# A change to a kernel

A Trainium2 kernel in raw Bass. Each change is traced through the code before it is run; then its result is given, and at the end why.

## The inputs

From the reference program:

~~~python
kernel_name = 'mk_xattn_ffn_d2_seqx_r4_9f5bfe'
~~~

The reference program's inputs, by name, type and shape:

~~~text
x: float32 [8, 256, 512]
ctx_2048: float32 [8, 256, 512]
mask_SxS2_bc0: bool [256, 256]
mask_BxS2_bk0: bool [8, 256]
L0_xattn_Wq: float32 [512, 512]
L0_xattn_bq: float32 [512]
L0_xattn_Wk: float32 [128, 512]
L0_xattn_bk: float32 [128]
L0_xattn_Wv: float32 [128, 512]
L0_xattn_bv: float32 [128]
L0_xattn_Wo: float32 [512, 512]
L0_xattn_bo: float32 [512]
L0_ffn_w1: float32 [1365, 512]
L0_ffn_w3: float32 [1365, 512]
L0_ffn_w2: float32 [512, 1365]
L1_ffn_router_w: float32 [32, 512]
L1_ffn_gate_w: float32 [32, 192, 512]
L1_ffn_up_w: float32 [32, 192, 512]
L1_ffn_down_w: float32 [32, 512, 192]
~~~

## The kernel

This version passes the check below. Parts that the changes do not touch are left out, as marked.

~~~python
from contextlib import ExitStack
import numpy as np
import concourse.bass as bass
from concourse import mybir
F32 = mybir.dt.float32
F16 = mybir.dt.float16
I32 = mybir.dt.int32
U32 = mybir.dt.uint32
U8 = mybir.dt.uint8
ALU = mybir.AluOpType
ACT = mybir.ActivationFunctionType
AX = mybir.AxisListType
P = 128
BATCH, SEQ, DM = 8, 256, 512
TOKENS = BATCH * SEQ
TT = SEQ // P
FT = DM // P
HEADS, GROUPS, HD = 32, 8, 16
HPG = HEADS // GROUPS
KVW = GROUPS * HD
HIDDEN = int(2 * DM * 4 / 3)
HT = -(-HIDDEN // P)
HPAD = HT * P
HPAIRS = -(-HT // 2)
EXPERTS, INTER, TOPK = 32, 192, 4
TILES = TOKENS // P
BS = 256
NBLK = TOKENS * TOPK // BS + EXPERTS - 1
SLOTS = NBLK * BS
EPS = 1e-5
MASKED = -60000.0
LEAST = -3.0e38
ROW_PAD = 4 * HD
ROW_MAX = ROW_PAD + 1
ROWS_A = ROW_MAX
ROWS_B = ROW_MAX + 3
G_SCALE = 1.0 / 64.0
P_SCALE = 256.0
HI, LO = 0, 1
PASSES = ((HI, HI), (LO, HI), (HI, LO))
LEFT_LOW_LAST = ((HI, HI), (HI, LO), (LO, HI))
def pair_width(hp):
    return min(2, HT - 2 * hp) * SEQ
def pick(view, n):
    if isinstance(n, int):
        return view[n]
    names = " ".join("bcde"[:len(view.shape) - 2])
    return view[bass.ds(n, 1)].rearrange(f"o a {names} -> (o a) {names}")
def early(n):
    return isinstance(n, int) and n < 2
def pipeline(eng, first, second, third):
    first(0, 0)
    first(1, 1)
    second(0, 0)
    first(2, 0)
    second(1, 1)
    third(0, 0)
    with eng.Fori(1, NBLK // 2) as i:
        for u in range(2):
            n = 2 * i + u
            first(n + 1, 1 - u)
            second(n, u)
            third(n - 1, 1 - u)
    second(NBLK - 1, 0)
    third(NBLK - 2, 1)
    third(NBLK - 1, 0)
def build(nc, x_d, ctx_d, ctxT_d, mq_d, mk_d, pad_d, wq_d, bq_d, wk_d, bk_d, wv_d, bv_d, wo_d, bo_d,
          w1_d, w3_d, w2_d, rw_d, gu_d, da_d, db_d, out_d):
    def dram(name, shape, dt):
        return nc.dram_tensor(name, shape, dt, kind="Internal").ap()
# ... lines 71 to 79 left out
    with ctx:
        def sb(name, shape, dt, scope=ctx):
            return scope.enter_context(nc.sbuf_tensor(name, shape, dt))
        def sem(name):
            return ctx.enter_context(nc.semaphore(name))
        bank = ctx.enter_context(nc.psum_tensor("bank", [P, 8, 512], F32))
# ... lines 86 to 98 left out
def dense_layers(nc, dense, sb, sem, bank, ident, ident16, ones16, route_w, route_e,
# ... lines 100 to 102 left out
    def t(name, shape, dt, scope=dense):
        return sb(name, shape, dt, scope)
# ... lines 105 to 194 left out
    S_SCALE = float(np.float32(1.0) / np.sqrt(np.float32(DM)))
    LN2, LN3, LN4 = range(3)
    T_ATTN_OUT, T_FFN, T_ROUTER = range(3)
    UNITS_B, UNITS_A = 16, 32
    A_IN_UP = {2: (1, 1, 1, 1), 3: (1, 1, 1, 1), 4: (1, 2, 1, 2), 5: (2, 2)}
    A_IN_DOWN = ((1, 3, 5, 7, 9), (1, 3, 5, 7, 9), (1, 3, 6, 9), ())
    A_UP = sum(sum(n) for n in A_IN_UP.values())
    assert A_UP + sum(len(run) for run in A_IN_DOWN) == UNITS_A
    EARLY_B = 3
    DVE_FRONT_STEPS, DVE_BACK_STEPS = 8, 42
    def a_in_up(hp, product):
        here = A_IN_UP.get(hp, (0, 0, 0, 0))
        first = sum(sum(n) for h, n in A_IN_UP.items() if h < hp) + sum(here[:product])
        return range(first, first + here[product])
    class Chain:
        def __init__(self, eng, sem_, per, b):
            self.eng, self.sem, self.per, self.b, self.n = eng, sem_, per, b, 0
        def then(self, ins, alone=False):
            self.n += 1
            ins.then_inc(self.sem, 1)
            if alone:
                wait_apart(self.eng, self.sem, self.b * self.per + self.n)
            else:
                self.eng.wait_ge(self.sem, self.b * self.per + self.n)
        def end(self):
            assert self.n == self.per, self.n
    def wait_apart(dve, semaphore, value):
        dve.wait_ge(semaphore, value)
        dve.memset(nothing[:, 0:1], 0.0)
    def all_steps(eng, front, step):
        front(0)
        with eng.Fori(0, BATCH - 1) as b:
            step(b, True)
        step(BATCH - 1, False)
# ... lines 229 to 231 left out
        def sp_wait(semaphore, value):
            value = sp.snap(value)
            sp.wait_ge(s["started"], 1)
            sp.wait_ge(semaphore, value)
        def rows(dram, b):
            return pick(dram.rearrange("(b t p) c -> b p t c", b=BATCH, p=P), b)
        def load_x(b):
            sp.dma_start(xin[:], pick(x_d, b).rearrange("(t p) d -> p t d", p=P)).then_inc(s["x_loaded"], 16)
        def load_ctx(b):
            sp.dma_start(ctx_raw[:], pick(ctx_d, b).rearrange("(t p) d -> p t d", p=P)).then_inc(s["ctx_loaded"], 16)
        def load_ctxT(b):
            sp.dma_start(ctxT_raw[:], pick(ctxT_d, b).rearrange("(t p) k -> p t k", p=P)
                         ).then_inc(s["ctxT_loaded"], 16)
# ... lines 245 to 263 left out
        def stack_maxima(c):
            sp.wait_ge(s["m_split"], c + 1)
            sp.dma_start(m_dram.rearrange("i h q -> h i q"), m16[:]).then_inc(s["m_stored"], 16)
            sp.wait_ge(s["m_stored"], c * 16 + 16)
            for tt in range(TT):
                sp.dma_start(q_stack[ROW_MAX:ROW_MAX + 3, :, tt * P:(tt + 1) * P],
                             m_dram[:, tt * HEADS:(tt + 1) * HEADS, :]).then_inc(s["m_stacked"], 16)
        def front(c):
            stack_keys_queries(c)
            sp.wait_ge(s["ctxT_lo"], c + 1)
            load_ctxT(c + 1)
            sp.wait_ge(s["biased"], c + 1)
            sp.wait_ge(s["xf_ready"], 2 * c + 2)
            load_x(c + 1)
            stack_maxima(c)
# ... lines 279 to 309 left out
    def _(pool):
        def context_low(c):
            pool.wait_ge(s["ctxT_hi"], c + 1)
            pool.tensor_tensor(ctxT16[:, LO], ctxT_raw[:], ctxT16[:, HI], ALU.subtract).then_inc(s["ctxT_lo"], 1)
        def deviations(asked, given, var_eps, rstd, first):
            for tt in range(TT):
                pool.wait_ge(s[asked], first + tt + 1)
                pool.tensor_tensor(rstd[:, tt:tt + 1], var_eps[:, tt:tt + 1], neg_half[:, 0:1],
                                   ALU.pow).then_inc(s[given], 1)
        def add_bias(c):
            pool.tensor_tensor(xres[:], xin[:], bo_row[:].unsqueeze(1).to_broadcast([P, TT, DM]),
                               ALU.add).then_inc(s["biased"], 1)
        def front(c):
            context_low(c)
            deviations("f_stats", "f_rstd", var_epsf, rstdf, c * TT)
            add_bias(c)
        def step(b, front_too):
            def inverse_deviation(ln):
                deviations("stats_ready", "rstd_ready", var_eps, rstd, b * 3 * TT + ln * TT)
# ... lines 329 to 331 left out
            pool.wait_ge(s["ctx_hi"], b + 1)
            pool.tensor_tensor(ctx16[:, LO], ctx_raw[:], ctx16[:, HI], ALU.subtract).then_inc(s["ctx_lo"], 1)
            inverse_deviation(LN2)
            if front_too:
                add_bias(b + 1)
            for hp in range(HPAIRS):
                w = pair_width(hp)
                pool.wait_ge(s["g_hi"], b * HPAIRS + hp + 1)
                pool.tensor_tensor(g16[:, LO, 2 * hp:2 * hp + w // SEQ, :].rearrange("p h n -> p (h n)"),
                                   g32[:, hp % 2, 0:w],
                                   g16[:, HI, 2 * hp:2 * hp + w // SEQ, :].rearrange("p h n -> p (h n)"),
                                   ALU.subtract).then_inc(s["g_lo"], 1)
            for ln in (LN3, LN4):
                inverse_deviation(ln)
                for tt in range(TT):
                    n = TT * (ln - LN3) + tt + 1
                    pool.wait_ge(s["rows_hi"], b * 4 + n)
                    pool.tensor_tensor(xs16[:, tt, LO], xn[:, tt], xs16[:, tt, HI],
                                       ALU.subtract).then_inc(s["rows_lo"], 1)
                if ln == LN3:
                    for et in range(FT):
                        pool.wait_ge(s["p_hi"], b * FT + et + 1)
                        pool.tensor_tensor(p16[:, LO, et], p32[:, et], p16[:, HI, et],
                                           ALU.subtract).then_inc(s["p_lo"], 1)
        pool.wait_ge(s["started"], 1)
        all_steps(pool, front, step)
    @block.scalar
    def _(act):
        def front_high(c):
            for i in range(2):
                act.wait_ge(s["f_transposed"], c * 2 + i + 1)
                act.copy(xTf16[:, HI, 2 * i:2 * i + 2, :].rearrange("p t n -> p (t n)"),
                         bank[:, 5 - i, :]).then_inc(s["f_hi"], 1)
        def queries_high(c, hts):
            for ht in hts:
                act.wait_ge(s["q_ready"], c * FT + ht // 2 * 2 + 2)
                act.activation(q16[:, HI, ht], bank[:, 5 - ht // 2, (ht % 2) * SEQ:(ht % 2 + 1) * SEQ],
                               ACT.Identity, bias=bq_col[:, ht:ht + 1]).then_inc(s["q_hi"], 1)
        def exponentials(b, u):
            if u >= 8:
                act.wait_ge(s["pv_done"], b * 4 + (u - 8) // 4 + 1)
            act.wait_ge(s["b_ready"], b * UNITS_B + u + 1)
            act.activation(probs[:, u % 8], bank[:, 2 * (u % 3):2 * (u % 3) + 2, :].rearrange("p a n -> p (a n)"),
                           ACT.Exp, scale=1.0 / 4.0).then_inc(s["exp_done"], 1)
        def front(c):
            front_high(c)
            queries_high(c, range(FT))
            for u in range(EARLY_B):
                exponentials(c, u)
        def step(b, front_too):
            def high_part(which, first_bank):
                for i in range(2):
                    act.wait_ge(s["transposed"], b * 6 + 2 * which + i + 1)
                    act.copy(xT16[:, HI, 2 * i:2 * i + 2, :].rearrange("p t n -> p (t n)"),
                             bank[:, first_bank + i, :]).then_inc(s["hi_ready"], 1)
# ... lines 387 to 413 left out
            def rows_high(ln):
                for tt in range(TT):
                    act.wait_ge(s["xn_ready"], b * 6 + 2 * ln + tt + 1)
                    act.copy(xs16[:, tt, HI], xn[:, tt]).then_inc(s["rows_hi"], 1)
# ... lines 418 to 440 left out
    def _(pe):
        def three(out, left, right, n, passes=(0, 1, 2), order=PASSES):
            for j in passes:
                lp, rp = order[j]
                for i in range(n):
                    last = pe.matmul(out, left(lp, i), right(rp, i), start=(i == 0 and j == 0),
                                     stop=(i == n - 1 and j == 2))
            return last
        def turn(src, banks, signal, before=()):
            for ft in range(FT):
                if ft == 2:
                    for semaphore, value in before:
                        pe.wait_ge(semaphore, value)
                for tt in range(TT):
                    last = pe.transpose(
                        bank[:, banks[ft // 2], (ft % 2) * SEQ + tt * P:(ft % 2) * SEQ + (tt + 1) * P],
                        src[:, tt, ft * P:(ft + 1) * P], ident[:])
                if ft % 2 == 1:
                    last.then_inc(s[signal], 1)
        def keys_values(c):
            pe.wait_ge(s["ctxT_hi"], c + 1)
            pe.wait_ge(s["ctxT_lo"], c + 1)
            three(bank[0:KVW, 4, 0:SEQ], lambda p, i: wk16[:, p, i, :], lambda p, i: ctxT16[:, p, i, :],
                  FT)
            for kt in range(TT):
                last = three(bank[:, 4, SEQ + kt * KVW:SEQ + (kt + 1) * KVW],
                             lambda p, i: ctxT16[:, p, i, kt * P:(kt + 1) * P],
                             lambda p, i: wv16[:, p, i, :], FT)
            last.then_inc(s["v_ready"], 1)
        def turn_front(c):
            pe.wait_ge(s["xf_ready"], c * 2 + 2)
            turn(xnf, (5, 4), "f_transposed", before=((s["k_split"], c + 1), (s["v_placed"], c + 1)))
        def queries(c, hts):
            pe.wait_ge(s["f_lo"], c * 2 + 2)
            for ht in hts:
                three(bank[:, 5 - ht // 2, (ht % 2) * SEQ:(ht % 2 + 1) * SEQ],
                      lambda p, i: wq16[:, p, i, ht * P:(ht + 1) * P],
                      lambda p, i: xTf16[:, p, i, :], FT).then_inc(s["q_ready"], 1)
        def stacked(c):
            pe.wait_ge(s["k_stacked"], c * 80 + 80)
            pe.wait_ge(s["q_stacked"], c * 64 + 64)
        def scores_a(c, units):
            for u in units:
                g, half, qt = u // 4, u // 2 % 2, u % 2
                if u >= 2:
                    pe.wait_ge(s["a_reduced"], c * UNITS_A + u - 1)
                for r in range(2):
                    h = HPG * g + 2 * half + r
                    last = pe.matmul(bank[:, 6 + u % 2, r * SEQ:(r + 1) * SEQ],
                                     q_stack[0:ROWS_A, h, qt * P:(qt + 1) * P],
                                     k_stack[0:ROWS_A, g, :], start=True, stop=True)
                last.then_inc(s["a_ready"], 1)
        def turn_maxima(c):
            pe.wait_ge(s["a_reduced"], c * UNITS_A + UNITS_A)
            pe.transpose(bank[:, 6, 0:P], row_max[:].rearrange("p t h -> p (t h)"),
                         ident[:]).then_inc(s["m_turned"], 1)
# ... lines 497 to 510 left out
        def early_b(b, units):
            if units[0] == 0:
                pe.wait_ge(s["m_stacked"], b * 32 + 32)
            for u in units:
                scores_b(b, u)
        def front(c):
            keys_values(c)
            turn_front(c)
            queries(c, range(FT))
            stacked(c)
            scores_a(c, range(UNITS_A))
            turn_maxima(c)
            early_b(c, range(EARLY_B))
        def step(b, front_too):
            c = b + 1
            def pv(quartet):
                gg, kt = quartet // 2, quartet % 2
                pe.wait_ge(s["exp_done"], b * UNITS_B + 4 * quartet + 4)
                if quartet == 2:
                    pe.wait_ge(s["raw_kept"], b * 2 + 1)
                for half in range(2):
                    for j in range(4):
                        last = pe.matmul(bank[32 * j:32 * j + 32, 6 + half, :], v_ones[:, kt, 4 * gg + j, :],
                                         probs[:, 4 * (quartet % 2) + j, half * 512:(half + 1) * 512],
                                         start=(kt == 0), stop=(kt == TT - 1), tile_position=(0, 32 * j))
                last.then_inc(s["pv_done"], 1)
# ... lines 537 to 570 left out
            for hp in range(HPAIRS):
# ... lines 572 to 575 left out
                for which, (w, signal) in enumerate(((w1t, "up1_ready"), (w3t, "up3_ready"))):
                    alike = pair_width(hp) // SEQ
                    for a in range(alike):
                        h0 = (2 * hp + a) * P
                        for part in (HI, LO):
                            if hp == 0 and part == LO:
                                pe.wait_ge(s["lo_ready"], b * 6 + 4)
                            for ft in range(FT):
                                last = pe.matmul(bank[:, 2 * (hp % 2) + which, a * SEQ:(a + 1) * SEQ],
                                                 w[:, ft, h0:h0 + P], xT16[:, part, ft, :],
                                                 start=(ft == 0 and part == HI), stop=(ft == FT - 1 and part == LO))
                        if a == alike - 1:
                            last.then_inc(s[signal], 1)
# ... lines 589 to 591 left out
            for part, ready in ((HI, "g_hi"), (LO, "g_lo")):
                for tt in range(TT):
                    for ht in range(HT):
                        if tt == 0:
                            pe.wait_ge(s[ready], b * HPAIRS + ht // 2 + 1)
                        last = pe.matmul(bank[:, 4 + tt, :], g16[:, part, ht, tt * P:(tt + 1) * P], w2t[:, ht, :],
                                         start=(ht == 0 and part == HI), stop=(ht == HT - 1 and part == LO))
                        if part == LO and ht == HT - 1:
                            last.then_inc(s["down_ready"], 1)
                        if front_too and ht in A_IN_DOWN[TT * part + tt]:
                            scores_a(c, range(unit, unit + 1))
                            unit += 1
# ... lines 604 to 606 left out
            for tt in range(TT):
                pe.wait_ge(s["rows_hi"], b * 4 + tt + 1)
                for et in range(FT):
                    for part in (HI, LO):
                        pe.matmul(bank[:, et, :], ctx16[:, part, tt, et * P:(et + 1) * P], xs16[:, tt, HI, :],
                                  start=(tt == 0 and part == HI), stop=False)
            pe.wait_ge(s["rows_lo"], b * 4 + 2)
            for et in range(FT):
# ... lines 615 to 618 left out
            for et in range(FT):
                pe.wait_ge(s["p_hi"], b * FT + et + 1)
                for tt in range(TT):
                    for part in (HI, LO):
                        pe.matmul(bank[:, 4 + tt, :], ctxT_kept[:, part, et, tt * P:(tt + 1) * P],
                                  p16[:, HI, et, :], start=(et == 0 and part == HI), stop=False)
            pe.wait_ge(s["p_lo"], b * FT + FT)
            for tt in range(TT):
# ... lines 627 to 643 left out
    def _(dve):
        def context_high(c):
            dve.wait_ge(s["ctxT_loaded"], c * 16 + 16)
            dve.tensor_copy(ctxT16[:, HI], ctxT_raw[:]).then_inc(s["ctxT_hi"], 1)
        def normalise(dst, src, tt, stats, moments, var_eps, rstd, asked, given, n, steps):
            steps.then(dve.bn_stats(stats[:, tt], src[:, tt]), alone=True)
            steps.then(dve.bn_aggr(moments[:, tt], stats[:, tt]))
            dve.tensor_scalar(var_eps[:, tt:tt + 1], moments[:, tt, 1:2], EPS, None, ALU.add).then_inc(s[asked], 1)
            dve.wait_ge(s[given], n + 1)
            return dve.tensor_scalar(dst[:, tt], src[:, tt], moments[:, tt, 0:1], rstd[:, tt:tt + 1],
                                     ALU.subtract, ALU.mult)
        def front_norm(c, steps):
            dve.wait_ge(s["x_loaded"], c * 16 + 16)
            for tt in range(TT):
                normalise(xnf, xin, tt, statsf, momentsf, var_epsf, rstdf, "f_stats", "f_rstd", c * TT + tt,
                          steps).then_inc(s["xf_ready"], 1)
        def place_keys_values(c, steps):
            dve.wait_ge(s["v_ready"], c + 1)
            steps.then(dve.tensor_scalar(k16[:, HI], bank[0:KVW, 4, 0:SEQ], bk_col[:, 0:1], None, ALU.add))
            dve.scalar_tensor_tensor(out=k16[:, LO], in0=bank[0:KVW, 4, 0:SEQ], scalar=bk_col[:, 0:1],
                                     in1=k16[:, HI], op0=ALU.add, op1=ALU.subtract).then_inc(s["k_split"], 1)
            for kt in range(TT):
                ins = dve.tensor_tensor(v_ones[:, kt, :, 0:HD],
                                        bank[:, 4, SEQ + kt * KVW:SEQ + (kt + 1) * KVW].rearrange(
                                            "p (g d) -> p g d", d=HD),
                                        bv_row[:].rearrange("p (g d) -> p g d", d=HD), ALU.add)
            ins.then_inc(s["v_placed"], 1)
        def front_low(c):
            for i in range(2):
                dve.wait_ge(s["f_hi"], c * 2 + i + 1)
                dve.tensor_tensor(xTf16[:, LO, 2 * i:2 * i + 2, :].rearrange("p t n -> p (t n)"),
                                  bank[:, 5 - i, :],
                                  xTf16[:, HI, 2 * i:2 * i + 2, :].rearrange("p t n -> p (t n)"),
                                  ALU.subtract).then_inc(s["f_lo"], 1)
        def queries_low(c, hts):
            for ht in hts:
                dve.wait_ge(s["q_hi"], c * FT + ht // 2 * 2 + 2)
                dve.scalar_tensor_tensor(out=q16[:, LO, ht],
                                         in0=bank[:, 5 - ht // 2, (ht % 2) * SEQ:(ht % 2 + 1) * SEQ],
                                         scalar=bq_col[:, ht:ht + 1], in1=q16[:, HI, ht], op0=ALU.add,
                                         op1=ALU.subtract).then_inc(s["q_split"], 1)
        def reduce_a(c, units):
            for u in units:
                g, half, qt = u // 4, u // 2 % 2, u % 2
                h = HPG * g + 2 * half
                dve.wait_ge(s["a_ready"], c * UNITS_A + u + 1)
                dve.memset(reduce_started[:, u % 2:u % 2 + 1], 0.0)
                for r in range(2):
                    last = dve.tensor_tensor_reduce(
                        out=biased_scores[:, 2 * (u % 2) + r], in0=bank[:, 6 + u % 2, r * SEQ:(r + 1) * SEQ],
                        in1=mask_q[:, qt, :], scale=1.0, scalar=LEAST, op0=ALU.add, op1=ALU.max,
                        accum_out=row_max[:, qt, h + r:h + r + 1])
                last.then_inc(s["a_reduced"], 1)
        def split_maxima(c, steps):
            dve.wait_ge(s["m_turned"], c + 1)
            turned = bank[0:TT * HEADS, 6, 0:P]
            steps.then(dve.tensor_scalar(m16[:, 0], turned, -1.0, None, ALU.mult))
            steps.then(dve.scalar_tensor_tensor(out=m_rest[:], in0=turned, scalar=-1.0, in1=m16[:, 0],
                                                op0=ALU.mult, op1=ALU.subtract))
            steps.then(dve.tensor_copy(m16[:, 1], m_rest[:]))
            dve.tensor_tensor(m16[:, 2], m_rest[:], m16[:, 1], ALU.subtract).then_inc(s["m_split"], 1)
        def front(c):
            steps = Chain(dve, s["front_step"], DVE_FRONT_STEPS, c)
            context_high(c)
            front_norm(c, steps)
            place_keys_values(c, steps)
            front_low(c)
            queries_low(c, range(FT))
            reduce_a(c, range(UNITS_A))
            split_maxima(c, steps)
            steps.end()
        def step(b, front_too):
# ... lines 716 to 718 left out
            def add_and_norm(ln, add):
                for tt in range(TT):
                    steps.then(add(tt))
                    normalise(xn, res, tt, stats, moments, var_eps, rstd, "stats_ready", "rstd_ready",
                              b * 3 * TT + ln * TT + tt, steps).then_inc(s["xn_ready"], 1)
            def low_part(which, first_bank):
                for i in range(2):
                    dve.wait_ge(s["hi_ready"], b * 6 + 2 * which + i + 1)
                    dve.tensor_tensor(xT16[:, LO, 2 * i:2 * i + 2, :].rearrange("p t n -> p (t n)"),
                                      bank[:, first_bank + i, :],
                                      xT16[:, HI, 2 * i:2 * i + 2, :].rearrange("p t n -> p (t n)"),
                                      ALU.subtract).then_inc(s["lo_ready"], 1)
            steps.then(dve.tensor_copy(ctxT_kept[:], ctxT16[:]))
            if front_too:
# ... lines 733 to 754 left out
            def add_attention(tt):
                dve.wait_ge(s["wo_ready"], b * 2 + tt + 1)
                return dve.tensor_tensor(res[:, tt], bank[:, tt, :], xres[:, tt], ALU.add)
# ... lines 758 to 781 left out
            def add_ffn(tt):
                dve.wait_ge(s["down_ready"], b * 2 + tt + 1)
                return dve.scalar_tensor_tensor(out=res[:, tt], in0=bank[:, 4 + tt, :], scalar=ffn_scale[:, 0:1],
                                                in1=res[:, tt], op0=ALU.mult, op1=ALU.add)
# ... lines 786 to 799 left out
            def add_channels(tt):
                dve.wait_ge(s["ch_ready"], b * 2 + tt + 1)
                return dve.scalar_tensor_tensor(out=res[:, tt], in0=bank[:, 4 + tt, :], scalar=1.0 / P_SCALE,
                                                in1=res[:, tt], op0=ALU.mult, op1=ALU.add)
# ... lines 804 to 820 left out
            dve.wait_ge(s["rows_lo"], b * 4 + 4)
            dve.tensor_copy(route_e[:, bass.ds(b * TT, TT), :], idx8[:, :, 0:TOPK])
            dve.tensor_tensor(route_w[:, bass.ds(b * TT, TT), :], top8[:, :, 0:TOPK],
                              top_inv[:].unsqueeze(2).to_broadcast([P, TT, TOPK]), ALU.mult)
            steps.end()
# ... lines 826 to 829 left out
def prepare(nc, scope, sb, sem, bank, ident, ident16, ones16, wq16, wk16, wv16, wo16, rw16, w1t, w3t, w2t,
# ... lines 831 to 834 left out
    def t(name, shape, dt):
        return sb(name, shape, dt, scope)
    split = [(wk_d, wk16, KVW), (wv_d, wv16, KVW), (wq_d, wq16, DM), (wo_d, wo16, DM), (rw_d, rw16, EXPERTS)]
    raw = [t(f"raw{i}", [P, FT, n], F32) for i, (_, _, n) in enumerate(split)]
    w1_raw = t("w1_raw", [P, FT, HIDDEN], F32)
    w3_raw = t("w3_raw", [P, FT, HIDDEN], F32)
# ... lines 841 to 859 left out
    TAIL = HIDDEN - (HT - 1) * P
    with nc.Block() as block:
        @block.sync
        def _(sp):
            sp.dma_start(w1_raw[:], w1_d).then_inc(ternary_loaded[0], 16)
            sp.dma_start(w3_raw[:], w3_d).then_inc(ternary_loaded[1], 16)
            sp.wait_ge(w2_zeroed, 1)
            sp.dma_start(w2_raw[:, 0:HT - 1, :],
                         w2_d[0:(HT - 1) * P].rearrange("(t p) d -> p t d", p=P)).then_inc(ternary_loaded[2], 16)
            sp.dma_start(w2_raw[0:TAIL, HT - 1, :], w2_d[(HT - 1) * P:HIDDEN]).then_inc(ternary_loaded[2], 16)
            for i, (src, _, _) in enumerate(split):
                sp.dma_start(raw[i][:], src).then_inc(ws_loaded, 16)
            sp.wait_ge(pad_made, 1)
            sp.dma_start(padbias_dram, pad16[:]).then_inc(pad_stored, 16)
            sp.wait_ge(pad_stored, 16)
        @block.scalar
        def _(act):
            for i, w in enumerate((w1_raw, w3_raw, w2_raw)):
                act.wait_ge(ternary_loaded[i], 32 if i == 2 else 16)
                flat = w[:].rearrange("p t n -> p (t n)")
                n = flat.shape[1] // FT
                for part in range(FT):
                    if i or part:
                        act.wait_ge(magnitudes_made, i * FT + part)
                    act.activation(magnitudes[:, 0:n], flat[:, part * n:(part + 1) * n], ACT.Abs,
                                   accum_out=part_sums[:, i, part:part + 1]).then_inc(magnitudes_made, 1)
            act.wait_ge(ws_loaded, 16 * len(split))
            for i, (_, dst, _) in enumerate(split):
                act.copy(dst[:, HI], raw[i][:]).then_inc(w_hi, 1)
        @block.gpsimd
        def _(pool):
# ... lines 891 to 901 left out
            for m in (ident, ident16):
                pool.affine_select(out=m[:], in_=m[:], compare_op=ALU.not_equal, fill=1.0, base=0,
                                   pattern=[[-1, P]], channel_multiplier=1).then_inc(pool_made, 1)
            for i, (_, dst, _) in enumerate(split):
                pool.wait_ge(w_hi, i + 1)
                pool.tensor_tensor(dst[:, LO], raw[i][:], dst[:, HI], ALU.subtract)
        @block.tensor
        def _(pe):
            pe.wait_ge(ones_made, 1)
            for i in range(3):
                pe.wait_ge(magnitudes_made, (i + 1) * FT)
                pe.matmul(bank[:, i, 0:FT], ones32[:], part_sums[:, i, :], start=True,
                          stop=True).then_inc(totals_made, 1)
        @block.vector
        def _(dve):
            count = [0]
            def step(ins):
                count[0] += 1
                ins.then_inc(pre_step, 1)
                dve.wait_ge(pre_step, count[0])
# ... lines 922 to 931 left out
            flat = [w1_raw[:].rearrange("p t n -> p (t n)"), w3_raw[:].rearrange("p t n -> p (t n)"),
                    w2_raw[:].rearrange("p t n -> p (t n)")]
            for i, (w, dst) in enumerate(((flat[0], w1t[:, :, 0:HIDDEN]), (flat[1], w3t[:, :, 0:HIDDEN]),
                                          (flat[2], w2t[:]))):
                dve.wait_ge(totals_made, i + 1)
# ... lines 937 to 943 left out
                step(dve.scalar_tensor_tensor(out=dst, in0=shaped[0], scalar=thresholds[:, i, 0:1], in1=shaped[1],
                                              op0=ALU.is_gt, op1=ALU.subtract))
            dve.tensor_scalar(half_s1[:], scales[:, 0:1], 0.5, None, ALU.mult)
            step(dve.tensor_tensor(s12[:], scales[:, 0:1], scales[:, 1:2], ALU.mult))
# ... lines 948 to 953 left out
def expert_layer(nc, scope, sb, sem, bank, ident16, ones16, route_w, route_e, gu_d, da_d, db_d, x3_dram,
                 xn_dram, y_dram, eid_dram, out_d):
    def t(name, shape, dt):
        return sb(name, shape, dt, scope)
    GU = 2 * INTER
# ... lines 959 to 962 left out
    before = t("before", [P, P], F16)
# ... lines 964 to 987 left out
    POOL_ROWS = 2
# ... lines 989 to 991 left out
    pool_nothing = t("pool_nothing", [1, 1], F32)
    index = t("index", [P, 2, TT], U32)
    xg = t("xg", [P, 2, TT, 2 * DM], F16)
    xgT = t("xgT", [P, 2, 2, FT, BS], F16)
    gu_raw = t("gu_raw", [P, 2, FT, GU], F32)
    dn_raw = t("dn_raw", [P, 2, 2, DM], F32)
    gu16 = t("gu16", [P, 2, 2, FT, GU], F16)
    dn16 = t("dn16", [P, 2, 2, 2, DM], F16)
    silu_g = t("silu_g", [P, 2, 2 * BS], F32)
    h32 = t("h32", [P, 2, 2 * BS], F32)
    h16 = t("h16", [P, 2, 2, 2 * BS], F16)
    y32 = t("y32", [P, 2, TT, DM], F32)
    NY = 16
    yg = t("yg", [P, NY, DM], F32)
    acc = t("acc", [P, TILES, DM], F32)
    names = ("iotas member_ready counted blocks_ready based slots_ready eid_ready eid_out eid_in "
             "table_ready index_set rows_ready pool_hot_made hot_made hot_used x3_loaded route_step gu_hi dn_hi gu_lo dn_lo x_turned xT_hi xT_lo gate_ready "
             "silu_done h_ready h_hi h_lo y_ready y_act y_dve added out_stored "
             "padded tri_ready ").split()
    s = {n: sem("e_" + n) for n in names}
    gu_loaded, dn_loaded, xg_loaded, y_stored = (
        [sem(f"e_{n}{u}") for u in range(2)] for n in ("gu_loaded", "dn_loaded", "xg_loaded", "y_stored"))
    y_gathered = [sem(f"e_y_gathered{i}") for i in range(NY)]
    block = scope.enter_context(nc.Block())
    @block.sync
    def _(sp):
        sp.wait_ge(s["eid_ready"], 1)
        sp.dma_start(eid_dram.rearrange("(p o) -> p o", o=1), eid_i[:]).then_inc(s["eid_out"], 16)
        sp.wait_ge(s["eid_out"], 16)
        sp.dma_start(eids[:], eid_dram.rearrange("(o p) -> o p", o=1)).then_inc(s["eid_in"], 16)
        sp.wait_ge(s["eid_in"], 16)
        sp.wait_ge(s["padded"], 1)
        def gate_up_weights(n, u):
            e = sp.value_load(eids[0:1, bass.ds(n, 1)], min_val=0, max_val=EXPERTS - 1)
            if not early(n):
                sp.wait_ge(s["gu_lo"], n - 1)
            sp.dma_start(gu_raw[:, u], gu_d[bass.ds(e, 1)].rearrange("o p t n -> (o p) t n")).then_inc(gu_loaded[u], 16)
        def down_weights(n, u):
            e = sp.value_load(eids[0:1, bass.ds(n, 1)], min_val=0, max_val=EXPERTS - 1)
            if not early(n):
                sp.wait_ge(s["dn_lo"], n - 1)
            sp.dma_start(dn_raw[:, u, 0], da_d[bass.ds(e, 1)].rearrange("o p n -> (o p) n")).then_inc(dn_loaded[u], 16)
            sp.dma_start(dn_raw[64:P, u, 1], db_d[bass.ds(e, 1)].rearrange("o p n -> (o p) n")).then_inc(dn_loaded[u], 16)
        for u in range(2):
            gate_up_weights(u, u)
            down_weights(u, u)
        sp.dma_start(acc[:], x3_dram.rearrange("(t p) c -> p t c", p=P)).then_inc(s["x3_loaded"], 16)
        with sp.Fori(1, NBLK // 2) as i:
            for u in range(2):
                gate_up_weights(2 * i + u, u)
                down_weights(2 * i + u, u)
        gate_up_weights(NBLK - 1, 0)
        down_weights(NBLK - 1, 0)
        for tile in range(TILES):
            sp.wait_ge(s["added"], TOPK * (tile + 1))
            sp.dma_start(out_d[tile * P:(tile + 1) * P], acc[:, tile]).then_inc(s["out_stored"], 16)
        sp.wait_ge(s["out_stored"], 16 * TILES)
    @block.gpsimd
    def _(pool):
        pool.memset(before[:], 1.0)
        pool.memset(starts_ends[:], 1.0).then_inc(s["iotas"], 1)
# ... lines 1053 to 1055 left out
        pool.iota(token_i[:], pattern=[[P, TILES]], base=0, channel_multiplier=1).then_inc(s["iotas"], 1)
        pool.wait_ge(s["iotas"], 1)
        pool.affine_select(out=before[:], in_=before[:], compare_op=ALU.is_gt, fill=0.0, base=0,
                           pattern=[[1, P]], channel_multiplier=-1).then_inc(s["tri_ready"], 1)
        pool.affine_select(out=starts_ends[:, 0:EXPERTS], in_=starts_ends[:, 0:EXPERTS], compare_op=ALU.is_gt,
                           fill=0.0, base=0, pattern=[[1, EXPERTS]], channel_multiplier=-1).then_inc(s["tri_ready"], 1)
        pool.affine_select(out=starts_ends[:, EXPERTS:], in_=starts_ends[:, EXPERTS:], compare_op=ALU.is_ge,
                           fill=0.0, base=0, pattern=[[1, EXPERTS]], channel_multiplier=-1).then_inc(s["tri_ready"], 1)
        def gather(n, u):
            pool.tensor_copy(index[:, u], table[:, bass.ds(TT * n, TT)]).then_inc(s["index_set"], 1)
            pool.wait_ge(s["index_set"], n + 1)
            pool.tensor_tensor(pool_nothing[:], ones16[0:1, 0:1], ones16[0:1, 0:1], ALU.add)
            for tt in range(TT):
                pool.indirect_dma_start(out=xg[:, u, tt, :], out_offset=None, in_=xn_dram,
                                        in_offset=bass.IndirectOffsetOnAxis(ap=index[:, u, tt:tt + 1], axis=0)
                                        ).then_inc(xg_loaded[u], 16)
        def split_down(n, u):
            pool.wait_ge(s["dn_hi"], n + 1)
            pool.tensor_tensor(dn16[:, u, LO], dn_raw[:, u], dn16[:, u, HI], ALU.subtract).then_inc(s["dn_lo"], 1)
        def gather_split(n, u):
            if not (isinstance(n, int) and n == NBLK - 1):
                pool.wait_ge(s["x_turned"], 2 * n + 2)
                gather(n + 2, u)
            split_down(n, u)
            pool.wait_ge(s["h_hi"], n + 1)
            pool.tensor_tensor(h16[:, u, LO], h32[:, u], h16[:, u, HI], ALU.subtract).then_inc(s["h_lo"], 1)
        pool.wait_ge(s["rows_ready"], 1)
        for c in range(0, TILES * TOPK, POOL_ROWS):
            pool.tensor_scalar(row_hot[:, c], place16[:], row_f[:, c:c + 1], None,
                               ALU.is_equal).then_inc(s["pool_hot_made"], 1)
        pool.wait_ge(s["table_ready"], 1)
        gather(0, 0)
        gather(1, 1)
        pipeline(pool, lambda n, u: None, gather_split, lambda n, u: None)
        pool.wait_ge(xg_loaded[1], 32 * (NBLK // 2 + 1))
        pool.wait_ge(y_stored[0], 16 * (NBLK // 2 + 2))
        pool.wait_ge(y_stored[1], 16 * (NBLK // 2 + 1))
        for c in range(TILES * TOPK):
            if c >= NY:
                pool.wait_ge(s["added"], c - NY + 1)
            pool.indirect_dma_start(out=yg[:, c % NY], out_offset=None, in_=y_dram,
                                    in_offset=bass.IndirectOffsetOnAxis(ap=slot_u[:, c:c + 1], axis=0)
                                    ).then_inc(y_gathered[c % NY], 16)
    @block.scalar
    def _(act):
        def split(n, u):
            act.wait_ge(gu_loaded[u], n * 8 + 16 - 8 * u)
            if not early(n):
                act.wait_ge(s["gate_ready"], n - 1)
            act.copy(gu16[:, u, HI], gu_raw[:, u]).then_inc(s["gu_hi"], 1)
            act.wait_ge(s["x_turned"], n * 2 + 1)
            act.copy(xgT[:, u, HI].rearrange("p t n -> p (t n)"), bank[:, 0, :].bitcast(F16)).then_inc(s["xT_hi"], 1)
        def gate(n, u):
            act.wait_ge(s["gate_ready"], n + 1)
            act.activation(silu_g[:, u, 0:BS], bank[:, 2 + 2 * u, 0:BS], ACT.Silu)
            act.activation(silu_g[64:P, u, BS:2 * BS], bank[0:64, 3 + 2 * u, 0:BS], ACT.Silu).then_inc(s["silu_done"], 1)
            act.wait_ge(s["h_ready"], n + 1)
            act.copy(h16[:, u, HI], h32[:, u]).then_inc(s["h_hi"], 1)
        def store(n, u):
            act.wait_ge(y_stored[u], n * 8 + 16 - 8 * u)
            act.wait_ge(s["y_ready"], n * 2 + 1)
            act.copy(y32[:, u, 0], bank[:, 6, :]).then_inc(s["y_act"], 1)
            act.wait_ge(s["y_act"], n + 1)
            act.wait_ge(s["y_dve"], n + 1)
            dst = pick(y_dram.rearrange("(n t p) c -> n p t c", n=NBLK, p=P), n)
            act.dma_start(dst, y32[:, u]).then_inc(y_stored[u], 16)
        pipeline(act, split, gate, store)
    @block.tensor
    def _(pe):
        pe.wait_ge(s["member_ready"], 1)
        pe.wait_ge(s["tri_ready"], 3)
        pe.matmul(bank[:, 0, :], before[:], member[:].rearrange("p t e -> p (t e)"), start=True, stop=True)
        for d in range(1, TILES):
# ... lines 1129 to 1138 left out
        def turn(n, u):
            pe.wait_ge(xg_loaded[u], n * 16 + 32 - 16 * u)
            if not (isinstance(n, int) and n < 1):
                pe.wait_ge(s["xT_hi"], n)
                pe.wait_ge(s["xT_lo"], n)
            for part in (HI, LO):
                for ft in range(FT):
                    for tt in range(TT):
                        last = pe.transpose(bank[:, part, :].bitcast(F16)[:, ft * BS + tt * P:ft * BS + (tt + 1) * P],
                                            xg[:, u, tt, part * DM + ft * P:part * DM + (ft + 1) * P], ident16[:])
                last.then_inc(s["x_turned"], 1)
        def gate_up(n, u):
            pe.wait_ge(s["gu_lo"], n + 1)
            pe.wait_ge(s["xT_hi"], n + 1)
            pe.wait_ge(s["xT_lo"], n + 1)
            if not early(n):
                pe.wait_ge(s["h_ready"], n - 1)
            for m, out in enumerate((bank[:, 2 + 2 * u, 0:BS], bank[:, 2 + 2 * u, BS:2 * BS], bank[:, 3 + 2 * u, 0:BS])):
                for ft in range(FT):
                    for j, (lp, rp) in enumerate(PASSES):
                        last = pe.matmul(out, gu16[:, u, lp, ft, m * P:(m + 1) * P], xgT[:, u, rp, ft, :],
                                         start=(ft == 0 and j == 0), stop=(ft == FT - 1 and j == 2))
            last.then_inc(s["gate_ready"], 1)
        def down(n, u):
            pe.wait_ge(s["dn_lo"], n + 1)
            pe.wait_ge(s["h_lo"], n + 1)
            if not (isinstance(n, int) and n < 1):
                pe.wait_ge(s["y_act"], n)
                pe.wait_ge(s["y_dve"], n)
            for tt in range(TT):
                for kt in range(2):
                    for j, (lp, rp) in enumerate(PASSES):
                        last = pe.matmul(bank[:, 6 + tt, :], h16[:, u, lp, kt * BS + tt * P:kt * BS + (tt + 1) * P],
                                         dn16[:, u, rp, kt, :], start=(kt == 0 and j == 0), stop=(kt == 1 and j == 2))
                last.then_inc(s["y_ready"], 1)
        for c in range(TILES * TOPK):
            pe.wait_ge(s["hot_made"], c + 1)
            pe.wait_ge(s["pool_hot_made"], c // POOL_ROWS + 1)
            pe.matmul(bank[:, 3, 0:P], row_hot[:, c, :], token_hot[:, c, :], start=(c == 0),
                      stop=(c == TILES * TOPK - 1)).then_inc(s["hot_used"], 1)
        pipeline(pe, turn, gate_up, down)
    @block.vector
    def _(dve):
        count = [0]
        def step(ins):
            count[0] += 1
            ins.then_inc(s["route_step"], 1)
            dve.wait_ge(s["route_step"], count[0])
        dve.memset(dn_raw[0:64, :, 1], 0.0).then_inc(s["padded"], 1)
        for u in range(2):
            dve.memset(h32[0:64, u, BS:2 * BS], 0.0).then_inc(y_stored[u], 16)
        dve.wait_ge(s["iotas"], 5)
        dve.tensor_copy(block_f[:], block_i[:])
        dve.tensor_copy(place16[:], place_i[:])
        dve.tensor_copy(token_f[:], token_i[:])
        step(dve.tensor_copy(expert_f[:], expert_i[:]))
        shape = [P, TILES * TOPK, EXPERTS]
        step(dve.tensor_tensor(chosen[:], route_e[:].rearrange("p t k -> p (t k)").unsqueeze(2).to_broadcast(shape),
                               expert_f[:].unsqueeze(1).to_broadcast(shape), ALU.is_equal))
        dve.tensor_reduce(member[:], chosen[:].rearrange("p (t k) e -> p t e k", k=TOPK), AX.X,
                          ALU.max).then_inc(s["member_ready"], 1)
        dve.wait_ge(s["counted"], 1)
        step(dve.tensor_scalar(count_i[:], bank[0:EXPERTS, 1, 0:1], float(BS - 1), None, ALU.add))
        step(dve.tensor_scalar(blocks_i[:], count_i[:], BS.bit_length() - 1, None, ALU.logical_shift_right))
        step(dve.tensor_copy(blocks_f[:], blocks_i[:]))
        dve.tensor_scalar(blocks_row[:], ones16[0:EXPERTS, :], blocks_f[:, 0:1], None,
                          ALU.mult).then_inc(s["blocks_ready"], 1)
        dve.wait_ge(s["based"], 1)
        dve.tensor_scalar(base[:, 0:EXPERTS], bank[:, 2, 0:EXPERTS], float(BS), None, ALU.mult)
        step(dve.tensor_scalar(ended[:], bank[:, 2, EXPERTS:2 * EXPERTS], block_f[:, 0:1], None, ALU.is_le))
        step(dve.tensor_reduce(eid_f[:], ended[:], AX.X, ALU.add))
# ... lines 1210 to 1227 left out
                dve.tensor_scalar(row_hot[:, c], place16[:], row_f[:, c:c + 1], None, ALU.is_equal)
            tile = c // TOPK
            dve.tensor_scalar(token_hot[:, c], place16[:], col_f[:, c:c + 1], token_f[:, tile:tile + 1],
                              ALU.is_equal, ALU.mult).then_inc(s["hot_made"], 1)
        dve.wait_ge(s["hot_used"], TILES * TOPK)
        dve.tensor_copy(table[:], bank[:, 3, 0:P]).then_inc(s["table_ready"], 1)
        def split_down(u):
            dve.tensor_copy(dn16[:, u, HI], dn_raw[:, u]).then_inc(s["dn_hi"], 1)
        def split(n, u):
            dve.wait_ge(s["gu_hi"], n + 1)
            dve.tensor_tensor(gu16[:, u, LO], gu_raw[:, u], gu16[:, u, HI], ALU.subtract).then_inc(s["gu_lo"], 1)
            dve.wait_ge(s["x_turned"], n * 2 + 2)
            dve.tensor_copy(xgT[:, u, LO].rearrange("p t n -> p (t n)"), bank[:, 1, :].bitcast(F16)).then_inc(s["xT_lo"], 1)
        def gate(n, u):
            dve.wait_ge(s["silu_done"], n + 1)
            dve.tensor_tensor(h32[:, u, 0:BS], silu_g[:, u, 0:BS], bank[:, 2 + 2 * u, BS:2 * BS], ALU.mult)
            dve.tensor_tensor(h32[64:P, u, BS:2 * BS], silu_g[64:P, u, BS:2 * BS], bank[64:P, 3 + 2 * u, 0:BS],
                              ALU.mult).then_inc(s["h_ready"], 1)
        def leave(n, u):
            dve.wait_ge(y_stored[u], n * 8 + 16 - 8 * u)
            dve.wait_ge(s["y_ready"], n * 2 + 2)
            dve.tensor_copy(y32[:, u, 1], bank[:, 7, :]).then_inc(s["y_dve"], 1)
            if not (isinstance(n, int) and n >= NBLK - 2):
                dve.wait_ge(dn_loaded[u], n * 16 + 64 - 16 * u)
                split_down(u)
        for u in range(2):
            dve.wait_ge(dn_loaded[u], 32)
            split_down(u)
        pipeline(dve, split, gate, leave)
        for c in range(TILES * TOPK):
            tile, k = c // TOPK, c % TOPK
            if c == 0:
                dve.wait_ge(s["x3_loaded"], 16)
            else:
                dve.wait_ge(s["added"], c)
            dve.wait_ge(y_gathered[c % NY], 16 * (c // NY + 1))
            dve.scalar_tensor_tensor(out=acc[:, tile], in0=yg[:, c % NY], scalar=route_w[:, tile, k:k + 1],
                                     in1=acc[:, tile], op0=ALU.mult, op1=ALU.add).then_inc(s["added"], 1)
def kernel(x, ctx_2048, mask_SxS2_bc0, mask_BxS2_bk0, L0_xattn_Wq, L0_xattn_bq, L0_xattn_Wk, L0_xattn_bk,
           L0_xattn_Wv, L0_xattn_bv, L0_xattn_Wo, L0_xattn_bo, L0_ffn_w1, L0_ffn_w3, L0_ffn_w2,
           L1_ffn_router_w, L1_ffn_gate_w, L1_ffn_up_w, L1_ffn_down_w):
    import concourse.bacc as bacc
    from concourse.bass_utils import run_bass_kernel_spmd
    def tiled(w):
        w = np.asarray(w).T
        return w.reshape(-1, P, w.shape[1]).transpose(1, 0, 2)
    def words(m):
        return np.ascontiguousarray(m).view(np.int32)
# ... lines 1276 to 1305 left out
    for name, a in arrays.items():
        given[name] = np.ascontiguousarray(a)
        args[name + "_d"] = nc.dram_tensor(name, given[name].shape, mybir.dt.from_np(given[name].dtype),
                                           kind="ExternalInput").ap()
    out = nc.dram_tensor("out", (TOKENS, DM), F32, kind="ExternalOutput").ap()
# ... lines 1311 to 1314 left out
~~~

## The check

Each version is built for the chip and then run in the instruction-level simulator with its race detector on. The run must end, and the outputs must be finite and agree with the reference within bounds. A version can fail by a data race, a semaphore race, a deadlock, NaN or inf, wrong values, a read of memory that it has not written, or a refusal by the build. The simulator fills memory that was never written with NaN and refuses most reads of bytes that still belong to an earlier tile.

## Change 1, to the kernel above

~~~diff
--- before.py
+++ after.py
@@ -1007,7 +1007,7 @@
     names = ("iotas member_ready counted blocks_ready based slots_ready eid_ready eid_out eid_in "
              "table_ready index_set rows_ready pool_hot_made hot_made hot_used x3_loaded route_step gu_hi dn_hi gu_lo dn_lo x_turned xT_hi xT_lo gate_ready "
              "silu_done h_ready h_hi h_lo y_ready y_act y_dve added out_stored "
-             "padded tri_ready ").split()
+             "half_h_lo tri_ready ").split()
     s = {n: sem("e_" + n) for n in names}
     gu_loaded, dn_loaded, xg_loaded, y_stored = (
         [sem(f"e_{n}{u}") for u in range(2)] for n in ("gu_loaded", "dn_loaded", "xg_loaded", "y_stored"))
@@ -1020,7 +1020,6 @@
         sp.wait_ge(s["eid_out"], 16)
         sp.dma_start(eids[:], eid_dram.rearrange("(o p) -> o p", o=1)).then_inc(s["eid_in"], 16)
         sp.wait_ge(s["eid_in"], 16)
-        sp.wait_ge(s["padded"], 1)
         def gate_up_weights(n, u):
             e = sp.value_load(eids[0:1, bass.ds(n, 1)], min_val=0, max_val=EXPERTS - 1)
             if not early(n):
@@ -1031,7 +1030,9 @@
             if not early(n):
                 sp.wait_ge(s["dn_lo"], n - 1)
             sp.dma_start(dn_raw[:, u, 0], da_d[bass.ds(e, 1)].rearrange("o p n -> (o p) n")).then_inc(dn_loaded[u], 16)
-            sp.dma_start(dn_raw[64:P, u, 1], db_d[bass.ds(e, 1)].rearrange("o p n -> (o p) n")).then_inc(dn_loaded[u], 16)
+            for half in range(2):
+                sp.dma_start(dn_raw[64 * half:64 * half + 64, u, 1],
+                             db_d[bass.ds(e, 1)].rearrange("o p n -> (o p) n")).then_inc(dn_loaded[u], 16)
         for u in range(2):
             gate_up_weights(u, u)
             down_weights(u, u)
@@ -1078,7 +1079,8 @@
                 gather(n + 2, u)
             split_down(n, u)
             pool.wait_ge(s["h_hi"], n + 1)
-            pool.tensor_tensor(h16[:, u, LO], h32[:, u], h16[:, u, HI], ALU.subtract).then_inc(s["h_lo"], 1)
+            pool.tensor_tensor(h16[:, u, LO, 0:BS], h32[:, u, 0:BS], h16[:, u, HI, 0:BS],
+                               ALU.subtract).then_inc(s["h_lo"], 1)
         pool.wait_ge(s["rows_ready"], 1)
         for c in range(0, TILES * TOPK, POOL_ROWS):
             pool.tensor_scalar(row_hot[:, c], place16[:], row_f[:, c:c + 1], None,
@@ -1162,14 +1164,15 @@
         def down(n, u):
             pe.wait_ge(s["dn_lo"], n + 1)
             pe.wait_ge(s["h_lo"], n + 1)
+            pe.wait_ge(s["half_h_lo"], n + 1)
             if not (isinstance(n, int) and n < 1):
                 pe.wait_ge(s["y_act"], n)
                 pe.wait_ge(s["y_dve"], n)
+            passes = [(0, lp, rp) for lp, rp in PASSES] + [(1, HI, HI), (1, HI, LO)]
             for tt in range(TT):
-                for kt in range(2):
-                    for j, (lp, rp) in enumerate(PASSES):
-                        last = pe.matmul(bank[:, 6 + tt, :], h16[:, u, lp, kt * BS + tt * P:kt * BS + (tt + 1) * P],
-                                         dn16[:, u, rp, kt, :], start=(kt == 0 and j == 0), stop=(kt == 1 and j == 2))
+                for j, (kt, lp, rp) in enumerate(passes):
+                    last = pe.matmul(bank[:, 6 + tt, :], h16[:, u, lp, kt * BS + tt * P:kt * BS + (tt + 1) * P],
+                                     dn16[:, u, rp, kt, :], start=(j == 0), stop=(j == len(passes) - 1))
                 last.then_inc(s["y_ready"], 1)
         for c in range(TILES * TOPK):
             pe.wait_ge(s["hot_made"], c + 1)
@@ -1184,7 +1187,6 @@
             count[0] += 1
             ins.then_inc(s["route_step"], 1)
             dve.wait_ge(s["route_step"], count[0])
-        dve.memset(dn_raw[0:64, :, 1], 0.0).then_inc(s["padded"], 1)
         for u in range(2):
             dve.memset(h32[0:64, u, BS:2 * BS], 0.0).then_inc(y_stored[u], 16)
         dve.wait_ge(s["iotas"], 5)
@@ -1243,15 +1245,18 @@
             dve.tensor_tensor(h32[:, u, 0:BS], silu_g[:, u, 0:BS], bank[:, 2 + 2 * u, BS:2 * BS], ALU.mult)
             dve.tensor_tensor(h32[64:P, u, BS:2 * BS], silu_g[64:P, u, BS:2 * BS], bank[64:P, 3 + 2 * u, 0:BS],
                               ALU.mult).then_inc(s["h_ready"], 1)
+            dve.wait_ge(s["h_hi"], n + 1)
+            dve.tensor_tensor(h16[0:64, u, HI, BS:2 * BS], h32[64:P, u, BS:2 * BS], h16[64:P, u, HI, BS:2 * BS],
+                              ALU.subtract).then_inc(s["half_h_lo"], 1)
         def leave(n, u):
             dve.wait_ge(y_stored[u], n * 8 + 16 - 8 * u)
             dve.wait_ge(s["y_ready"], n * 2 + 2)
             dve.tensor_copy(y32[:, u, 1], bank[:, 7, :]).then_inc(s["y_dve"], 1)
             if not (isinstance(n, int) and n >= NBLK - 2):
-                dve.wait_ge(dn_loaded[u], n * 16 + 64 - 16 * u)
+                dve.wait_ge(dn_loaded[u], n * 24 + 96 - 24 * u)
                 split_down(u)
         for u in range(2):
-            dve.wait_ge(dn_loaded[u], 32)
+            dve.wait_ge(dn_loaded[u], 48)
             split_down(u)
         pipeline(dve, split, gate, leave)
         for c in range(TILES * TOPK):
~~~

### Trace

1. Hunks in order.
 - `names`: "padded" is replaced by "half_h_lo", so the semaphore count is unchanged.
 - SP: `sp.wait_ge(s["padded"], 1)` is removed.
 - `down_weights`: db is now loaded twice, into `dn_raw[0:64, u, 1]` and `dn_raw[64:128, u, 1]`, each adding 16 to `dn_loaded[u]`.
 - Pool `gather_split`: the low part of h16 covers columns 0:BS only.
 - PE `down`: waits on `half_h_lo`; five passes into banks 6 and 7.
 - DVE: the `dn_raw[0:64, :, 1]` memset is removed; `gate` gains a wait on `h_hi` and a subtract into `h16[0:64, u, HI, BS:2*BS]`; the `dn_loaded` waits become 48 and `n*24+96-24*u`.

2. Removed `padded`. Its one printed increment was on the removed memset and its one printed wait is gone too. Who now writes `dn_raw[0:64, u, 1]` before DVE's `split_down(u)` copies `dn_raw[:, u]`? The `half == 0` DMA does, and the copy waits for `dn_loaded[u]` at 48. One `down_weights` call gives 16 (da) + 2×16 (db) = 48, so all three transfers must have landed. Pool's `split_down` follows `dn_hi`, so it reads the same finished bytes. No byte of dn_raw is left unwritten.

3. Shapes of the new DMA. INTER is 192 = 128 + 64, so db has 64 rows per expert, as the old destination `dn_raw[64:P, u, 1]` shows. `64*half:64*half+64` gives 0:64 and 64:128, each 64 rows by 512. The two destinations are disjoint, and both reuse the loaded register value `e`.

4. Counts in `leave(n, u)`, which needs the weights of block n+2.
 - NBLK = 8192/256 + 31 = 63.
 - n=0, u=0: 96, which is blocks 0 and 2 (2×48).
 - n=1, u=1: 24+96-24 = 96, blocks 1 and 3.
 - n=30, u=0: 816 = 17×48, the even blocks 0 to 32.
 - n=59, u=1: 1416+72 = 1488 = 31×48, the odd blocks 1 to 61.
 - n=60, u=0, reached in the loop at i=30, u=1: 1440+96 = 1536 = 32×48, the even blocks 0 to 62.
 The calls for 61 and 62 come with Python integers and skip the wait. All counts agree.

5. Can increments of two batches mix on one `dn_loaded[u]`? The Trainium skill's DMA page warns that two transfers in flight on one semaphore can fill each other's count. Here the wait is for the whole sum of the three issued. The next batch for that u is behind `sp.wait_ge(s["dn_lo"], n - 1)`: block 2 needs `dn_lo` ≥ 1, which follows Pool's split of block 0, which follows `dn_hi`, which follows DVE's wait for 48. So no later increment can exist while an earlier wait is open. The same chain orders the overwrite of dn_raw after both DVE's and Pool's reads.

6. The new subtract in `gate(n, u)`. Inputs `h32[64:P, u, BS:2*BS]` and `h16[64:P, u, HI, BS:2*BS]` are both in SBUF and start at partition 64; the output starts at partition 0. Is that legal on VectorE? The skill's VectorE page ties the hang and the back end's refusal to the starts of the two inputs, which match here; an output start that differs from the last output's only makes the instruction held. Each operand has 64 partitions by 256 elements, and all starts are on quadrant boundaries. The kernel already moves 64 partitions between halves with `silu_g[64:P, ...]` from `bank[0:64, ...]`, on ScalarE. Dtypes are fp32, fp16 in, fp16 out, the mix that DVE already uses for `gu16` LO.

7. Ordering of its reads and its write. h32's upper half is written by DVE with `h_ready`; ScalarE waits `h_ready` n+1, copies all of `h32[:, u]` into `h16[:, u, HI]`, and raises `h_hi`. DVE then waits `h_hi` n+1. This closes the read of h32, the read of h16, and the write over the zeros ScalarE just put in `h16[0:64, u, HI, BS:]`. Those zeros still have a source, since the `h32[0:64, u, BS:2*BS]` memset is kept.

8. Does Pool touch those bytes concurrently? Its read is now `h16[:, u, HI, 0:BS]`, columns 0 to 255, while DVE writes columns 256 to 511. Had Pool kept the full width there would be an unordered pair; the narrowed slice closes it. `h16[:, u, LO, BS:]` is no longer written, so a reader must be excluded: the only kt=1 passes are `(1, HI, HI)` and `(1, HI, LO)`, with lp = HI in both. No LO read exists at columns 256 and above.

9. PE reads. `down(n)` waits `h_lo` n+1, which implies `h_hi` n+1, and `half_h_lo` n+1, raised once per `gate(n)`: 1 for block 0, 31 for block 30, 63 for block 62. Both writers of the HI columns are covered.

10. Reuse two blocks later. ScalarE's copy for n+2 overwrites the bytes DVE wrote for n and PE read. It waits `h_ready` n+3, behind `gate_ready` n+3 from `gate_up(n+2)`. On PE, `down(n)` belongs to trip n+1 and `gate_up(n+2)` to trip n+2; the skill's TensorE page states that matmuls complete in program order. `down(n)` had itself waited for `half_h_lo` and `h_lo`, so DVE's subtract and Pool's reads of h32 and h16 for n are finished as well. Overwriting h32 in `gate(n+2)` follows `silu_done` n+3, the same chain.

11. Deadlock through DVE's new wait? DVE in `gate(n)` stalls for ScalarE's copy. Between its silu and that copy ScalarE waits only for `h_ready`, already raised. Before that it needs `gate_ready` n+1, and in trip n its own `split(n+1)` needs weights and `x_turned`. PE's `gate_up(n)` needs `gu_lo` and `xT_lo` of n, which DVE gave in trip n-1. PE's `down(n-1)` needs `half_h_lo` n, raised in DVE's trip n-1, before `leave(n-1)` waits for `y_ready`. For block 0, `second(0, 0)` runs on DVE before any `third`. The graph has no cycle.

12. Values. For kt=1, h16 HI holds h_lo on partitions 0:64 and h_hi on 64:128, while both halves of `dn16[:, u, rp, 1]` hold the same db rows, high or low by rp. `(1, HI, HI)` gives (h_lo + h_hi)·d_hi and `(1, HI, LO)` gives (h_lo + h_hi)·d_lo. The old three products are all there, plus the tiny h_lo·d_lo. kt=0 keeps its three passes. `start=(j == 0)` and `stop` at j = 4 form one group per bank. Nothing is counted twice, since kt=1 no longer has the `(LO, HI)` pass.

13. The parts of expert_layer left out could hold another use of `padded` or `dn_loaded`; nothing printed suggests one. The riskiest new access is DVE's write of `h16[0:64, u, HI, BS:2*BS]` between ScalarE's copy and PE's read. It is closed by `dve.wait_ge(s["h_hi"], n + 1)` before, `pe.wait_ge(s["half_h_lo"], n + 1)` after, and Pool's slice `0:BS` beside it. The forecast is that the version passes.

Verdict before the run: it passes the check (chance of passing: 90 in 100).

### Result

The version passed the check.

## Why change 1 passed

A near version failed with a data race:

~~~text
RaceCondition: Serialization hazard (Pool instruction with Q7 core 4 reading SBUF partitions 64-79 then Pool instruction with Q7 core 0 reading SBUF partitions 64-79): the earlier instruction is Pool instruction #276 and engine Pool is only synchronized with Pool instructions through #272 when the current instruction issues; two Q7 cores both reading, or both writing, the same 16 SBUF partitions at the same time can corrupt data and hang the Pool engine (seen on trn2 hardware). Make the Pool engine wait for the earlier instruction's completion before it issues the current one.
Earlier instruction:
[cut]
~~~

From that version to this one (the hunks that bear on the fault; 3 others are left out):

~~~diff
--- before.py
+++ after.py
@@ -1074,7 +1073,5 @@
         def split_down(n, u):
             pool.wait_ge(s["dn_hi"], n + 1)
-            pool.tensor_tensor(dn16[:, u, LO, 0], dn_raw[:, u, 0], dn16[:, u, HI, 0], ALU.subtract)
-            pool.tensor_tensor(dn16[64:P, u, LO, 1], dn_raw[64:P, u, 1], dn16[64:P, u, HI, 1],
-                               ALU.subtract).then_inc(s["dn_lo"], 1)
+            pool.tensor_tensor(dn16[:, u, LO], dn_raw[:, u], dn16[:, u, HI], ALU.subtract).then_inc(s["dn_lo"], 1)
         def gather_split(n, u):
             if not (isinstance(n, int) and n == NBLK - 1):
@@ -1083,6 +1080,5 @@
             split_down(n, u)
             pool.wait_ge(s["h_hi"], n + 1)
-            pool.tensor_tensor(h16[:, u, LO, 0:BS], h32[:, u, 0:BS], h16[:, u, HI, 0:BS], ALU.subtract)
-            pool.tensor_tensor(h16[0:64, u, HI, BS:2 * BS], h32[64:P, u, BS:2 * BS], h16[64:P, u, HI, BS:2 * BS],
+            pool.tensor_tensor(h16[:, u, LO, 0:BS], h32[:, u, 0:BS], h16[:, u, HI, 0:BS],
                                ALU.subtract).then_inc(s["h_lo"], 1)
         pool.wait_ge(s["rows_ready"], 1)
@@ -1169,4 +1165,5 @@
             pe.wait_ge(s["dn_lo"], n + 1)
             pe.wait_ge(s["h_lo"], n + 1)
+            pe.wait_ge(s["half_h_lo"], n + 1)
             if not (isinstance(n, int) and n < 1):
                 pe.wait_ge(s["y_act"], n)
@@ -1250,4 +1246,7 @@
             dve.tensor_tensor(h32[64:P, u, BS:2 * BS], silu_g[64:P, u, BS:2 * BS], bank[64:P, 3 + 2 * u, 0:BS],
                               ALU.mult).then_inc(s["h_ready"], 1)
+            dve.wait_ge(s["h_hi"], n + 1)
+            dve.tensor_tensor(h16[0:64, u, HI, BS:2 * BS], h32[64:P, u, BS:2 * BS], h16[64:P, u, HI, BS:2 * BS],
+                              ALU.subtract).then_inc(s["half_h_lo"], 1)
         def leave(n, u):
             dve.wait_ge(y_stored[u], n * 8 + 16 - 8 * u)
~~~

The weakest place is the subtract that builds `h16[0:64, u, HI, BS:2 * BS]` from `h32[64:P, ...]` and `h16[64:P, ...]`. Here VectorE runs it, fenced by `dve.wait_ge(s["h_hi"], n + 1)` before and `pe.wait_ge(s["half_h_lo"], n + 1)` after, while Pool keeps to columns `0:BS`.

The near version ran it on Pool, straight after a subtract starting at partition 0. The deciding rule comes from the message, in which core 4 and then core 0 read partitions 64-79: cores are counted from the operand's start, so at start 64 core 0 reads partitions 64-79, which core 4 reads for a start-0 operand. Two cores must not read the same 16 partitions without a completion wait.

The near `split_down` has the same shape: `dn16[:, u, LO, 0]`, then `dn16[64:P, u, LO, 1]`, no wait between. The part of the message shown does not name the source lines; the `split_down` pair is issued first, so it is the likely one.

This version removes both. One full-width `dn16[:, u, LO]` subtract remains, usable because this version loads db into both halves, and both Pool subtracts start at partition 0, so each core stays on its own partitions.

The trace in hindsight. Steps 6 to 9 carried the forecast: the operand starts, the `h_hi` wait, Pool's `0:BS` slice and the `half_h_lo` wait. Recounted: NBLK is 63; the `dn_loaded` waits 96, 816, 1488 and 1536 are 2, 17, 31 and 32 times 48. 

One real risk went unexamined: two Q7 cores reading the same partitions. Step 8 checks only the byte overlap between Pool and DVE. The hazard is absent because the changed Pool subtract and `split_down` both start at partition 0.

Step 13 admits the left-out lines of expert_layer. The pass settles, for the checker, step 6's doubt about an output starting at partition 0 and step 11's doubt about a deadlock; neither is settled for a chip, not run.

To carry over. When a change splits a Pool instruction by partitions or shifts data between partitions there, list which 16 partitions each core reads, counting cores from each operand's start, and look for a completion wait between neighbouring Pool instructions whose starts differ.
